# A change to a kernel

A Trainium2 kernel in raw Bass. Each change is traced through the code before it is run; then its result is given, and at the end why.

## The inputs

The reference program's inputs, by name, type and shape:

~~~text
x: float32 [8, 128, 512]
ctx_4096: float32 [8, 128, 512]
mask_BxSxS2_bk0: bool [8, 128, 128]
L0_xattn_position_bias: float32 [32, 128, 128]
L0_xattn_ln_weight: float32 [512]
L0_xattn_w_q: float32 [4096, 512]
L0_xattn_w_k: float32 [4096, 512]
L0_xattn_w_v: float32 [4096, 512]
L0_xattn_w_out: float32 [512, 4096]
L0_ffn_weight: float32 [512, 512]
L0_ffn_bias: float32 [512]
L0_ffn_gate_w: float32 [8, 512]
L0_ffn_in_channel_scale: float32 [8, 512]
L0_ffn_out_channel_scale: float32 [8, 512]
~~~

## The kernel

This version passes the check below. Parts that the changes do not touch are left out, as marked.

~~~python
from contextlib import ExitStack
import concourse.bass as bass
from concourse import mybir
F32 = mybir.dt.float32
F32R = mybir.dt.float32r
BF16 = mybir.dt.bfloat16
ALU = mybir.AluOpType
ACT = mybir.ActivationFunctionType
AX = mybir.AxisListType
P = 128
B = 8
D = 512
DC = D // P
NH = 32
HALF = B // 2
HT = HALF * P
VG = D // P
NG = NH // VG
NPAIR = NH // 2
NVG = NG // 2
E = 8
EPS = 1e-5
STACK = 64
# ... lines 24 to 28 left out
SLOT = {1: 0, 6: 1, 2: 2, 5: 3, 7: 4, 4: 5, 3: 6}
PART = {1: 0, 6: 1, 2: 1, 5: 2, 7: 2, 4: 3, 3: 3}
PARTS = (slice(0, 1), slice(1, 3), slice(3, 5), slice(5, 7))
# ... lines 32 to 35 left out
VALUES = [("V", g, t) for g in range(NVG) for t in range(HALF)]
KEYS = [("K", p) for p in range(NPAIR)]
QUERIES = [("Q", p) for p in range(NPAIR)]
def groups():
    order = KEYS[0:2]
    for g in range(NVG):
        k = 2 + 3 * g
        order = order + VALUES[4 * g:4 * g + 2] + KEYS[k:k + 1] + VALUES[4 * g + 2:4 * g + 4] + KEYS[k + 1:k + 3]
    return order + KEYS[14:] + QUERIES
# ... lines 45 to 51 stand in the diff
    def put(cycle, slot, *found):
        beside.setdefault((cycle, slot), []).extend(found)
    def weights_at(m):
        return at[KEYS[m]] if m < NPAIR else at[QUERIES[m - NPAIR]]
    for m in range(NPAIR + 2):
        k = weights_at(m)
        near = m > 0 and weights_at(m - 1) == k - 1
        if m:
            put(k, 4 if near else 1, ("WX", m + 1, 0))
        put(k, 6 if near else 5, ("WX", m + 1, 1))
        put(k + 1, 1, ("WX", m + 1, 2))
        if m <= NPAIR:
            put(k + 1, 0, ("WL", m + 2, 0))
        put(k + 1, 2, ("WX", m + 1, 3))
        if m <= NPAIR:
            put(k + 1, 2, ("WL", m + 2, 1))
# ... lines 68 to 130 left out
    def product(n, i):
        return [("P", n, i), (READ[i], n)] + ([("SAVE", n, READ[i])] if n < NKV and READ[i] in RESULT else [])
    steps = [("WARM",), ("WS", 0), *[("WX", 0, part) for part in range(4)], ("WL", 1, 0), ("WL", 1, 1), ("VL", 0), ("WS", 1),
             ("CX", 1), ("CX", 2), *product(0, 1), ("CT", "T3"), ("CT", "T1"), ("CX", 7), ("WX", 1, 0), *product(0, 2),
             *product(1, 1), ("CT", "T2"), ("CX", 6), ("P", 0, 7), ("CX", 5), *product(0, 6), ("CT", "T4"), ("CX", 3), ("CX", 4),
             *product(0, 5), *product(0, 7)[1:]]
    for k in range(at[QUERIES[1]] + 1):
# ... lines 138 to 144 left out
        for slot in range(7):
            if slot in new:
                steps += product(k, new[slot])
            if slot in old:
                steps += product(k - 1, old[slot])
            steps += beside.get((k, slot), [])
    def slot(j, early, middle, late, extra=()):
# ... lines 152 to 200 stand in the diff
    group_at = {group: n for n, group in enumerate(GROUPS)}
    def count(*kinds):
        found = [step for step in steps if step[0] in kinds]
        assert len(set(found)) == len(found)
        return {step: n + 1 for n, step in enumerate(found)}
    nth_product = {step[1:]: n for step, n in count("P").items()}
    assert len(nth_product) == 7 * len(GROUPS)
    nth_act_read = count("E1", "C11")
    nth_dve_read = count("E6", "E65", "C22", "C12", "C21")
    nth_out = {step[1:]: n for step, n in count("OUT").items()}
    nth_split = {step[1:]: n for step, n in count("WX").items()}
# ... lines 212 to 216 left out
    unit_at = {unit: j for j, unit in enumerate(UNITS)}
    with ExitStack() as ctx:
# ... lines 219 to 227 left out
        w_stage = sb("w_stage", [P, 8, 2 * P], F32)
        w_hi, w_lo = sb("w_hi", [P, 7, 2 * P], F32R), sb("w_lo", [P, 7, 2 * P], F32R)
        ring = sb("ring", [P, 3, 4, 512], F32)
        mask_neg = sb("mask_neg", [P, B, P], BF16)
        bias_raw = sb("bias_raw", [P, 2, P], F32)
# ... lines 233 to 240 left out
        logit_neg_max = sb("logit_neg_max", [P, B], F32)
# ... lines 242 to 248 left out
        x_hi, x_lo = sb("x_hi", [P, 7, 2, 512], F32R), sb("x_lo", [P, 7, 2, 512], F32R)
        k_first, v_first = sb("k_first", [P, 2, B * P], F32), sb("v_first", [P, B, 2 * P], F32)
        probs, probs_t = sb("probs", [P, 2, HALF, P], F32), sb("probs_t", [P, 2, HALF * P], F32)
        k_second, v_second = sb("k_second", [P, 2, B * P], F32), sb("v_second", [P, B, 2 * P], F32)
        o_hi, o_lo = sb("o_hi", [P, 2, B * P], F32R), sb("o_lo", [P, 2, B * P], F32R)
        wo_raw = sb("wo_raw", [P, 2, D], F32)
        wo_hi, wo_lo = sb("wo_hi", [P, 2, D], F32R), sb("wo_lo", [P, 2, D], F32R)
        ffn_bias_bc = sb("ffn_bias_bc", [P, D], F32)
        scales_raw = sb("scales_raw", [STACK, 2, D], F32)
        routing = sb("routing", [P, B, STACK], F32)
        gate_sb, exps = sb("gate_sb", [P, DC, E], F32), sb("exps", [P, B, E], F32)
        gap = sb("gap", [P, 12 * 256 - 3 * D - B * STACK - DC * E - B * E], F32)
        bias_mask = sb("bias_mask", [P, 2, HALF, P], F32)
        acc = sb("acc", [P, B, D], F32)
        k_tiles, v_tiles = [k_first, k_second], [v_first, v_second]
# ... lines 264 to 266 left out
        mask_words = early[:, 6, 0:B * P // 4].bitcast(mybir.dt.uint32)
        mask_u8 = early[:, 6, 0:B * P // 4].bitcast(mybir.dt.uint8).rearrange("p (b k) -> p b k", k=P)
        scaled_hi = x_hi[:, 0:4].rearrange("p b c t -> p b (c t)")
        scaled_lo = x_lo[:, 0:4].rearrange("p b c t -> p b (c t)")
        sign_w = x_hi[:, 4:6].rearrange("p b c t -> p (b c) t")
# ... lines 272 to 288 stand in the diff
        d_x, d_lnw, d_mask = [sem(f"d_x{n}") for n in range(4)], sem("d_lnw"), sem("d_mask")
        d_acc = sem("d_acc")
        d_k, d_v = [sem("d_k0"), sem("d_k1")], [sem("d_v0"), sem("d_v1")]
        d_bias, d_wo = [sem("d_bias0"), sem("d_bias1")], sem("d_wo")
        d_ffn_w, d_ffn_small, d_out = sem("d_ffn_w"), sem("d_ffn_small"), sem("d_out")
        pe_warm, pe_prod, pe_x, pe_s, pe_t = [sem(n) for n in ("pe_warm", "pe_prod", "pe_x", "pe_s", "pe_t")]
        pe_pv, pe_out, pe_nt, pe_gate, pe_rt = [sem(n) for n in ("pe_pv", "pe_out", "pe_nt", "pe_gate", "pe_rt")]
# ... lines 296 to 298 left out
        a_wo_hi = sem("a_wo_hi")
        a_nt, a_rexp, a_rt, a_os, a_yhi = sem("a_nt"), sem("a_rexp"), sem("a_rt"), sem("a_os"), sem("a_yhi")
# ... lines 301 to 303 left out
        v_chain, v_var, v_ms, v_sign = sem("v_chain"), sem("v_var"), sem("v_ms"), sem("v_sign")
        v_fvar, v_n, v_rmax, v_routing = sem("v_fvar"), sem("v_n"), sem("v_rmax"), sem("v_routing")
        v_y, v_ylo, v_prod, v_stats = sem("v_y"), sem("v_ylo"), sem("v_prod"), sem("v_stats")
        v_scales, v_last_res = sem("v_scales"), sem("v_last_res")
        v_vsum, v_vs4, v_xsum, v_res, v_start = sem("v_vsum"), sem("v_vs4"), sem("v_xsum"), sem("v_res"), sem("v_start")
        g_zero, g_ident, g_bm, g_wsum, g_wlo = sem("g_zero"), sem("g_ident"), sem("g_bm"), sem("g_wsum"), sem("g_wlo")
        g_wo_lo, g_xb, g_res, g_clear = sem("g_wo_lo"), sem("g_xb"), sem("g_res"), sem("g_clear")
# ... lines 311 to 316 stand in the diff
                    parts[step[0]](*step[1:])
        def banks_of(n):
            if n >= NKV + 2:
                return proj_bank
            return (proj_bank, out_bank, s_bank)[(n - NKV) % 3]
# ... lines 322 to 325 left out
        def weights_of(n):
            kind, *index = GROUPS[n]
            return index[0] + (NPAIR if kind == "Q" else 0)
        def group_with(m):
            return group_at[("K", m) if m < NPAIR else ("Q", m - NPAIR)]
        def low_done(m, part):
            if m < ON_POOL:
                return v_wlo, nth_split[m, part]
            return g_wlo, nth_split[m, part] - 4 * ON_POOL
# ... lines 335 to 344 left out
        def last_score(p):
            return max(unit_at[2 * p + k, half] for k in range(2) for half in range(2)) + 1
# ... lines 347 to 354 left out
        def _(sp):
            def pair_weights(m, row):
                w = wk if m < NPAIR else wq
                h = 2 * (m % NPAIR)
                if m and row == 0:
                    sp.wait_ge(*low_done(m - 1, 0))
                    sp.wait_ge(*low_done(m - 1, 1))
                    sp.wait_ge(g_wsum, 4 * m)
                elif m:
                    sp.wait_ge(*low_done(m - 1, 2))
                    sp.wait_ge(*low_done(m - 1, 3))
# ... lines 366 to 380 left out
            def save(n, name):
# ... lines 382 to 387 left out
                else:
                    pair, b = 2 * (2 * index[0] + i), j * HALF + index[1]
# ... lines 390 to 393 left out
            def mask_load():
# ... lines 395 to 397 left out
                sp.dma_start(lnw_bc, ln_w.rearrange("(a n) -> a n", a=1).to_broadcast([P, D])).then_inc(d_lnw, 16)
            def x_load(i):
                if i >= HALF:
                    sp.wait_ge(v_hs, i - HALF + 1)
                sp.dma_start(x_tiles[:, i % HALF], x[i]).then_inc(d_x[i % HALF], 16)
            def keys_and_values(p):
                if p >= NPAIR:
                    return
                saved(group_at["K", p])
                for t in range(HALF):
# ... lines 408 to 411 left out
                elif p == 1:
                    sp.wait_ge(pe_prod, max(last_of(n) for n in range(NKV)))
                else:
                    sp.wait_ge(pe_s, last_score(p - 2))
                sp.dma_start(k_tiles[p % 2][:], k_spill[p]).then_inc(d_k[p % 2], 16)
# ... lines 417 to 426 stand in the diff
                else:
                    sp.wait_ge(g_wo_lo, p)
                sp.dma_start(wo_raw[:], wo[p]).then_inc(d_wo, 16)
            def residual_load():
                sp.wait_ge(pe_x, B)
                for tiles in halves:
                    sp.dma_start(acc[:, tiles], x[tiles].rearrange("b t n -> t b n")).then_inc(d_acc, 16)
            def small_loads():
                sp.wait_ge(g_clear, 1)
                sp.dma_start(ffn_bias_bc[:], ffn_bias.rearrange("(a n) -> a n", a=1).to_broadcast([P, D])).then_inc(d_ffn_small, 16)
# ... lines 437 to 447 stand in the diff
                else:
# ... lines 449 to 455 stand in the diff
            pool.memset(ident[:], 0.0).then_inc(g_zero, 1)
            pool.wait_ge(g_zero, 1)
            pool.affine_select(out=ident[:], in_=ident[:], compare_op=ALU.not_equal, fill=1.0, base=0,
                               pattern=[[-1, P]], channel_multiplier=1).then_inc(g_ident, 1)
            def pair_sums(m):
                for row in range(2):
                    pool.wait_ge(d_w[row], 16 * (m + 1))
                pool.tensor_tensor(w_stage[:, 4], w_stage[:, 0], w_stage[:, 5], ALU.subtract).then_inc(g_wsum, 1)
                pool.wait_ge(g_wsum, 4 * m + 1)
                pool.tensor_tensor(w_stage[:, 1], w_stage[:, 6], w_stage[:, 4], ALU.subtract).then_inc(g_wsum, 1)
                pool.tensor_tensor(w_stage[:, 3], w_stage[:, 5], w_stage[:, 6], ALU.add).then_inc(g_wsum, 1)
                pool.wait_ge(g_wsum, 4 * m + 2)
                pool.tensor_tensor(w_stage[:, 7], w_stage[:, 2], w_stage[:, 1], ALU.subtract).then_inc(g_wsum, 1)
            def query_weights_low(m, part):
                if m < ON_POOL:
                    return
                hi, lo = split_tiles(m, part)
# ... lines 473 to 490 stand in the diff
                pool.memset(routing[:], 0.0).then_inc(g_clear, 1)
            def ffn_bias_on(i):
                if i == 0:
                    pool.wait_ge(d_ffn_small, 80)
                pool.wait_ge(v_n, i + 1)
                pool.tensor_tensor(acc[:, i, :], acc[:, i, :], ffn_bias_bc[:], ALU.add).then_inc(g_xb, 1)
            def last_sum(i):
# ... lines 498 to 501 left out
                pool.tensor_tensor(acc[:, i, :], acc[:, i, :], res_tiles[:, i % 2, :], ALU.add).then_inc(g_res, 1)
            walk({"WS": pair_sums, "WX": query_weights_low, "BM": bias_and_mask, "WO": output_weights_low, "SMALL": clear,
                  "NT": ffn_bias_on, "M": last_sum})
        @block.scalar
        def _(act):
            def first_read(n):
                act.wait_ge(pe_prod, nth_product[n, 1])
                if n >= 3 and n - 3 < NKV:
                    act.wait_ge(d_save[n % 3], 64 * (n // 3))
                elif n >= 3:
                    act.wait_ge(pe_s, last_score(n - 3 - NKV))
                act.activation(ring[:, n % 3, 0], banks_of(n)[0][:], ACT.Copy).then_inc(a_read, 1)
            def c11(n):
                act.wait_ge(pe_prod, nth_product[n, 2])
                act.activation(ring[:, n % 3, RESULT["C11"]], banks_of(n)[0][:], ACT.Copy).then_inc(a_read, 1)
            def weights_high(m, part):
                hi, _ = split_tiles(m, part)
                if part == 0:
                    act.wait_ge(d_w[0], 16 * (m + 1))
                else:
                    act.wait_ge(g_wsum, 4 * m + {1: 2, 2: 3, 3: 4}[part])
# ... lines 523 to 525 left out
                if before >= 0:
                    for i in SLOT:
                        if PART[i] == part:
                            act.wait_ge(pe_prod, nth_product[group_with(before), i])
                act.activation(hi, w_stage[:, STAGED[part]], ACT.Copy).then_inc(a_whi, 1)
            def values_high(g, i):
# ... lines 532 to 537 left out
                if g:
                    act.wait_ge(pe_prod, nth_product[group_at["V", g - 1, HALF - 1], i])
                act.activation(v_hi[:, SLOT[i]], V_SOURCE[i], ACT.Copy).then_inc(a_vhi, 1)
            def ctx_high(i):
# ... lines 542 to 545 left out
                act.activation(c_hi[:, SLOT[i]], CTX_SOURCE[i], ACT.Copy).then_inc(a_chi, 1)
# ... lines 547 to 555 left out
            def x_transposed(i):
# ... lines 557 to 560 left out
                act.activation(big_stage[:, 2 * half:2 * half + 2, :, t * P:(t + 1) * P].rearrange("p b c t -> p (b c) t"),
                               x_bank[i % 2][:].rearrange("p (c t) -> p c t", c=DC), ACT.Copy).then_inc(a_xt, 1)
            def x_high(i):
# ... lines 564 to 567 left out
                act.wait_ge(pe_prod, nth_product[group_at["V", NVG - 1, HALF - 1], i])
                act.activation(x_hi[:, SLOT[i]], X_SOURCE[i], ACT.Copy).then_inc(a_xhi, 1)
            def exponentials(j):
                act.wait_ge(v_max, j + 1)
                for b in range(HALF):
                    col = j % 2 * HALF + b
                    last = act.activation(probs[:, j % 2, b, :], probs[:, j % 2, b, :], ACT.Exp,
                                          bias=neg_max[:, col:col + 1], accum_out=row_sum[:, col:col + 1])
                last.then_inc(a_exp, 1)
            def transposed(j):
# ... lines 578 to 580 left out
                act.activation(probs_t[:, j % 2, :], t_bank[:], ACT.Copy).then_inc(a_pt, 1)
            def out_high(j):
                h, half = UNITS[j]
                act.wait_ge(pe_pv, j + 1)
                if h >= 2:
                    act.wait_ge(pe_out, max(nth_out[h // 2 - 1, half * HALF + b] for b in range(HALF)))
# ... lines 587 to 604 stand in the diff
                act.wait_ge(pe_rt, p + 1)
# ... lines 606 to 612 stand in the diff
                    act.wait_ge(v_y, 2 * p + k + 1)
                    act.activation(scaled_hi[:, 2 * k:2 * k + 2, toks], y_tiles[k].rearrange("p (c t) -> p c t", c=2),
                                   ACT.Copy).then_inc(a_yhi, 1)
            def out_scale(i):
                act.wait_ge(pe_os, i + 1)
                if i >= 4:
                    act.wait_ge(v_prod, i - 3)
                act.activation(out_scale_tiles[:, i % 4, :], out_bank[1][:], ACT.Copy).then_inc(a_os, 1)
            walk({"E1": first_read, "C11": c11, "WX": weights_high, "VX": values_high, "CX": ctx_high, "LN": layer_roots,
                  "RMS": rms_roots, "X": x_transposed, "XX": x_high, "EXP": exponentials, "T": transposed, "PV": out_high,
                  "WO": output_weights_high, "LN2": ffn_root, "TX": ffn_transposed, "G": router_exponentials,
                  "RTC": routing_transposed, "YL": scaled_high, "OS": out_scale})
        @block.vector
        def _(dve):
# ... lines 627 to 631 left out
            def e6(n):
                dve.wait_ge(pe_prod, nth_product[n, 6])
                dve.wait_ge(*read_done("E1", n))
                dve.tensor_tensor(ring[:, n % 3, 2], banks_of(n)[1][:], ring[:, n % 3, 0], ALU.add).then_inc(v_read, 1)
            def e65(n):
                dve.wait_ge(pe_prod, nth_product[n, 5])
                dve.tensor_tensor(ring[:, n % 3, 3], banks_of(n)[1][:], ring[:, n % 3, 0], ALU.add).then_inc(v_read, 1)
            def c22(n):
                dve.wait_ge(pe_prod, nth_product[n, 7])
                dve.wait_ge(*read_done("E65", n))
                dve.tensor_tensor(ring[:, n % 3, 3], banks_of(n)[0][:], ring[:, n % 3, 3], ALU.add).then_inc(v_read, 1)
            def c12(n):
                dve.wait_ge(pe_prod, nth_product[n, 3])
                dve.tensor_tensor(ring[:, n % 3, 0], banks_of(n)[1][:], ring[:, n % 3, 0], ALU.add).then_inc(v_read, 1)
            def c21(n):
                dve.wait_ge(pe_prod, nth_product[n, 4])
                dve.wait_ge(*read_done("E6", n))
                dve.tensor_tensor(ring[:, n % 3, 2], banks_of(n)[0][:], ring[:, n % 3, 2], ALU.add).then_inc(v_read, 1)
            def key_weights_low(m, part):
                if m >= ON_POOL:
                    return
                hi, lo = split_tiles(m, part)
                dve.wait_ge(a_whi, nth_split[m, part])
                dve.tensor_tensor(lo, w_stage[:, STAGED[part]], hi.bitcast(F32), ALU.subtract).then_inc(v_wlo, 1)
            def values_low(g, i):
                dve.wait_ge(a_vhi, nth_value_split[g, i])
                dve.tensor_tensor(v_lo[:, SLOT[i]], V_SOURCE[i], v_hi[:, SLOT[i]].bitcast(F32), ALU.subtract).then_inc(v_vlo, 1)
            def value_sums(g):
# ... lines 660 to 664 left out
                dve.tensor_tensor(big_stage[:, 2], big_stage[:, 0], big_stage[:, 2], ALU.subtract).then_inc(v_vsum, 1)
                dve.wait_ge(v_vsum, 3 * g + 2)
                dve.tensor_tensor(big_stage[:, 5], big_stage[:, 3], big_stage[:, 2], ALU.subtract).then_inc(v_vsum, 1)
            def value_last_sum(g):
                dve.wait_ge(v_vlo, nth_value_split[g, 5])
                dve.wait_ge(v_vsum, 3 * g + 3)
                dve.tensor_tensor(big_stage[:, 4], big_stage[:, 1], big_stage[:, 5], ALU.subtract).then_inc(v_vs4, 1)
            def ctx_sum(name):
                if name == "T3":
                    dve.wait_ge(d_ctx[2], 16)
                    dve.wait_ge(d_ctx[3], 16)
                    dve.tensor_tensor(c_sums[:, 0], c_raw[:, 3], c_raw[:, 2], ALU.subtract).then_inc(v_csum, 1)
                elif name == "T1":
                    dve.wait_ge(d_ctx[0], 16)
                    dve.tensor_tensor(c_sums[:, 1], c_raw[:, 2], c_raw[:, 0], ALU.subtract).then_inc(v_csum, 1)
# ... lines 680 to 703 left out
            def variances(half, ready):
                for i in range(B)[halves[half]]:
                    last = dve.bn_aggr(mean_var[:, i, :], stats[:, i, :])
                link(last)
                dve.tensor_scalar(var_eps[:, halves[half]], mean_var[:, halves[half], 1], EPS, None, ALU.add).then_inc(ready, 1)
            def input_statistics(half):
                for i in range(B)[halves[half]]:
                    dve.wait_ge(d_x[i % HALF], 16 * (half + 1))
                    last = dve.bn_stats(stats[:, i, :], x_tiles[:, i % HALF, :])
                link(last)
                variances(half, v_var)
            def mean_squares(half):
                tiles = halves[half]
# ... lines 717 to 721 left out
            def rms_reciprocals(half):
                dve.wait_ge(a_sqrt, ROOTS["rms", half])
                tiles = halves[half]
# ... lines 725 to 730 left out
            def normed(i):
                if i:
                    dve.wait_ge(v_h, i)
                dve.tensor_scalar(hs_tile, x_tiles[:, i % HALF, :], mean_var[:, i, 0:1], rstd[:, i:i + 1],
                                  ALU.subtract, ALU.mult).then_inc(v_hs, 1)
# ... lines 736 to 742 left out
            def x_low(i):
                dve.wait_ge(a_xhi, nth_x_split[i])
                dve.tensor_tensor(x_lo[:, SLOT[i]], X_SOURCE[i], x_hi[:, SLOT[i]].bitcast(F32), ALU.subtract).then_inc(v_xlo, 1)
            def residual(i):
                dve.wait_ge(d_acc, 16 * (i // HALF + 1))
# ... lines 748 to 750 left out
            def masks():
                dve.wait_ge(d_mask, 16)
                dve.tensor_scalar(mask_neg[:], mask_u8, -1.0, MASKED, ALU.add, ALU.mult).then_inc(v_mask, 1)
                dve.tensor_reduce(row_valid[:], mask_u8, axis=AX.X, op=ALU.max).then_inc(v_mask, 1)
            def scores(j):
                dve.wait_ge(pe_s, j + 1)
                dve.wait_ge(g_bm, j + 1)
# ... lines 758 to 762 left out
                dve.tensor_tensor(probs[:, j % 2], s_bank[j % 2][:].rearrange("p (b k) -> p b k", b=HALF),
                                  bias_mask[:, j % 2], ALU.add).then_inc(v_score, 1)
                dve.wait_ge(v_score, j + 1)
                dve.tensor_reduce(neg_max[:, halves[j % 2]], probs[:, j % 2], axis=AX.X, op=ALU.max, negate=True).then_inc(v_max, 1)
# ... lines 767 to 773 left out
            def out_low(j):
                h, half = UNITS[j]
                dve.wait_ge(a_ohi, j + 1)
                part = slice(half * HT, (half + 1) * HT)
                dve.tensor_tensor(o_lo[:, h % 2, part], o_bank[:], o_hi[:, h % 2, part].bitcast(F32),
                                  ALU.subtract).then_inc(v_olo, 1)
# ... lines 780 to 787 left out
            def signs(c):
                if c == 0:
                    dve.wait_ge(d_ffn_w, 16)
                    dve.wait_ge(pe_prod, 7 * len(GROUPS))
                    dve.wait_ge(pe_s, last_score(LAST - 2))
                link(dve.tensor_scalar(ffn_neg[:, c, :], ffn_raw[:, c, :], 0.0, None, ALU.is_lt))
                dve.scalar_tensor_tensor(out=sign_w[:, c, :], in0=ffn_raw[:, c, :], scalar=0.0, in1=ffn_neg[:, c, :],
                                         op0=ALU.is_gt, op1=ALU.subtract).then_inc(v_sign, 1)
            def ffn_statistics(b):
                dve.wait_ge(v_acc, nth_out[LAST, b])
                dve.bn_stats(stats[:, b, :], acc[:, b, :]).then_inc(v_stats, 1)
            def ffn_norms(half):
                dve.wait_ge(v_stats, (half + 1) * HALF)
                variances(half, v_fvar)
            def normal_tile(i):
                if i % HALF == 0:
                    tiles = halves[i // HALF]
# ... lines 805 to 811 stand in the diff
                                  ALU.subtract, ALU.mult).then_inc(v_n, 1)
            def split_scales():
                dve.wait_ge(d_ffn_small, 80)
                link(dve.tensor_copy(scales_split, scales_raw[:]))
                low = slice(32, 32 + E)
                dve.tensor_tensor(scales_split[low], scales_raw[low], scales_split[low].bitcast(F32),
                                  ALU.subtract).then_inc(v_scales, 1)
# ... lines 819 to 825 stand in the diff
                dve.wait_ge(a_rexp, p + 1)
                if p == 0:
                    dve.wait_ge(g_clear, 2)
                link(dve.reciprocal(exps_inv[:, pair], exps_sum[:, pair]))
                for i in (2 * p, 2 * p + 1):
                    high = routing[:, i, :].rearrange("p (a r) -> p a r", a=2)[:, :, 0:E]
                    last = dve.tensor_scalar(high.bitcast(F32R), exps[:, i, None, :].to_broadcast([P, 2, E]), exps_inv[:, i:i + 1],
                                             None, ALU.mult)
                link(last)
                for i in (2 * p, 2 * p + 1):
                    last = dve.scalar_tensor_tensor(out=routing[:, i, E:2 * E], in0=exps[:, i, :], scalar=exps_inv[:, i:i + 1],
                                                    in1=routing[:, i, 0:E], op0=ALU.mult, op1=ALU.subtract)
                last.then_inc(v_routing, 1)
            def scale_tiles(p):
                pair = slice(2 * p % 4, 2 * p % 4 + 2)
# ... lines 841 to 852 stand in the diff
                for k in range(2):
                    chunks = slice(2 * k, 2 * k + 2)
                    dve.wait_ge(a_yhi, 2 * p + k + 1)
                    dve.tensor_tensor(scaled_lo[:, chunks, toks], y_tiles[k].rearrange("p (c t) -> p c t", c=2),
                                      scaled_hi[:, chunks, toks].bitcast(F32), ALU.subtract).then_inc(v_ylo, 1)
            def scale_product(i):
# ... lines 859 to 862 left out
                dve.tensor_tensor(res_tiles[:, i % 2, :], proj_bank[i % 2][:], out_scale_tiles[:, i % 4, :],
                                  ALU.mult).then_inc(v_prod, 1)
                if i == B - 1:
                    dve.wait_ge(v_prod, B)
                    dve.wait_ge(g_xb, B)
                    dve.tensor_tensor(acc[:, i, :], acc[:, i, :], res_tiles[:, i % 2, :], ALU.add).then_inc(v_last_res, 1)
# ... lines 869 to 873 left out
                  "SCALES": split_scales, "G": logit_maxima, "ROUTE": route, "Y": scale_tiles, "YL": scaled_low, "M": scale_product})
        @block.tensor
        def _(pe):
            freed = {}
            def take(bank_tensor):
                if bank_tensor.name in freed:
                    pe.wait_ge(*freed[bank_tensor.name])
                return bank_tensor
            def read_by(bank_tensor, semaphore, value):
                freed[bank_tensor.name] = (semaphore, value)
            def both(pair, *index):
                return pair[0][index], pair[1][index]
            everything = slice(None)
            def three(to, pairs, done, first=True):
                for n, ((left_hi, left_lo), (right_hi, right_lo)) in enumerate(pairs):
                    pe.matmul(to[:], left_hi, right_hi, start=first and n == 0, stop=False, skip_group_check=True)
                    pe.matmul(to[:], left_lo, right_hi, start=False, stop=False, skip_group_check=True)
                    last = pe.matmul(to[:], left_hi, right_lo, start=False, stop=n == len(pairs) - 1, skip_group_check=True)
                last.then_inc(done, 1)
            def product(n, i):
                kind, *index = GROUPS[n]
                to = take(banks_of(n)[0 if i in FIRST_BANK else 1])
                acts, ready = ((x_hi, x_lo), (v_xlo, nth_x_split[i])) if kind == "Q" else ((c_hi, c_lo), ctx_low_done(i))
                if n in (0, NKV):
                    pe.wait_ge(*ready)
                if kind == "V":
                    if index[1] == 0:
                        pe.wait_ge(v_vlo, nth_value_split[index[0], i])
                    toks = slice(index[1] * P, (index[1] + 1) * P)
                    pairs = [(both(acts, everything, SLOT[i], c, toks), both((v_hi, v_lo), everything, SLOT[i], c)) for c in range(2)]
                else:
                    m = weights_of(n)
                    pe.wait_ge(*low_done(m, PART[i]))
                    weights = split_tiles(m, PART[i])
                    slot = SLOT[i] - PARTS[PART[i]].start
                    pairs = [(both(weights, everything, slot, slice(c * P, (c + 1) * P)), both(acts, everything, SLOT[i], c))
                             for c in range(2)]
                three(to, pairs, pe_prod, i in STARTS)
                read_by(to, *read_done(READ[i], n))
            def warm_up():
                pe.wait_ge(g_ident, 1)
                for _ in range(WARM_UP):
                    last = pe.transpose(s_bank[0][:, 0:P], ident[:], ident[:])
                last.then_inc(pe_warm, 1)
                pe.wait_ge(pe_warm, 1)
            def transpose_tile(to, tile, done):
                for c in range(DC):
                    last = pe.transpose(to[:, c * P:(c + 1) * P], tile[:, c * P:(c + 1) * P], ident[:])
                last.then_inc(done, 1)
# ... lines 923 to 926 left out
            def score(j):
# ... lines 928 to 934 left out
                for b in range(HALF):
                    keys = k_tiles[p % 2][:, i, half * HT + b * P:half * HT + (b + 1) * P]
                    last = pe.matmul(to[:, b * P:(b + 1) * P], queries[:, b * P:(b + 1) * P], keys, start=True, stop=True)
                last.then_inc(pe_s, 1)
                read_by(to, v_score, j + 1)
            def transpose_probs(j):
                pe.wait_ge(v_probs, j + 1)
                to = take(t_bank)
                for b in range(HALF):
                    last = pe.transpose(to[:, b * P:(b + 1) * P], probs[:, j % 2, b, :], ident[:])
                last.then_inc(pe_t, 1)
                read_by(to, a_pt, j + 1)
            def probs_times_values(j):
                h, half = UNITS[j]
# ... lines 949 to 951 left out
                to = take(o_bank)
                for b in range(HALF):
                    last = pe.matmul(to[:, b * P:(b + 1) * P], v_tiles[p % 2][:, half * HALF + b, i * P:(i + 1) * P],
                                     probs_t[:, j % 2, b * P:(b + 1) * P], start=True, stop=True)
                last.then_inc(pe_pv, 1)
# ... lines 957 to 977 stand in the diff
                        last = pe.matmul(to[:, i % 2 * E:i % 2 * E + E], nt_tiles[:, i % 4, c * P:(c + 1) * P], gate_sb[:, c, :],
                                         start=c == 0, stop=c == DC - 1)
                last.then_inc(pe_gate, 1)
# ... lines 981 to 987 stand in the diff
                read_by(to, a_rt, p + 1)
            def routed_scales(p):
                pe.wait_ge(a_rt, p + 1)
# ... lines 991 to 997 stand in the diff
                    last.then_inc(pe_scale, 1)
                    read_by(to, v_y, 2 * p + k + 1)
            def routed_out_scale(i):
                to = take(out_bank[1])
                pe.matmul(to[:], routing_t[:, i // 2 % 2, i % 2 * P:(i % 2 + 1) * P], scales_split[:, 1, :], start=True,
                          stop=True).then_inc(pe_os, 1)
                read_by(to, a_os, i + 1)
            def ffn_product(i):
                if i == 0:
                    pe.wait_ge(v_sign, DC)
                to = take(proj_bank[i % 2])
                toks = slice(i * P, (i + 1) * P)
                for c in range(DC):
# ... lines 1011 to 1013 left out
                    last = pe.matmul(to[:], scaled_lo[:, c, toks], sign_w[:, c, :], start=False, stop=c == DC - 1)
                last.then_inc(pe_ffn, 1)
# ... lines 1016 to 1048 left out
~~~

## The check

Each version is built for the chip and then run in the instruction-level simulator with its race detector on. The run must end, and the outputs must be finite and agree with the reference within bounds. A version can fail by a data race, a semaphore race, a deadlock, NaN or inf, wrong values, a read of memory that it has not written, or a refusal by the build. The simulator fills memory that was never written with NaN and refuses most reads of bytes that still belong to an earlier tile.

## Change 1, to the kernel above

~~~diff
--- before.py
+++ after.py
@@ -45,7 +45,11 @@
 GROUPS = groups()
 NKV = 2 * NPAIR
 LAST = NPAIR - 1
-UNITS = [(h, half) for h in range(NH - 2) for half in range(2)] + [(NH - 2, 0), (NH - 1, 0), (NH - 2, 1), (NH - 1, 1)]
+SPLIT = NH - 4
+UNITS = [(h, half) for h in range(SPLIT) for half in range(2)] + [(h, half) for half in range(2) for h in range(SPLIT, NH)]
+BIASES = list(range(SPLIT)) + 2 * list(range(SPLIT, NH))
+def bias_of(j):
+    return j // 2 if j < 2 * SPLIT else j - SPLIT
 def schedule():
     at = {group: n for n, group in enumerate(GROUPS)}
     beside = {}
@@ -152,49 +156,49 @@
         nxt = [("S", j + 1), ("EXP", j + 1)] if j + 1 < len(UNITS) else []
         norm = [("N", j + 1)] if j + 1 < len(UNITS) else []
         bias = [("BM", j + 2)] if j + 2 < len(UNITS) else []
-        load = [("BL", (j + 5) // 2)] if j % 2 and (j + 5) // 2 < NH else []
+        load = []
+        if 2 <= bias_of(j + 2) < len(BIASES) - 2 and bias_of(j + 2) != bias_of(j + 3):
+            load = [("BL", bias_of(j + 2) + 2)]
         return [*nxt, *early, *bias, *load, ("T", j), *middle, *norm, *extra, ("PV", j), *late]
     def outs(p, *which):
         return [("OUT", p, b) for b in which]
     q = at[QUERIES[0]]
-    for p in range(NPAIR):
+    for p in range(SPLIT // 2):
         j = 4 * p
         n = q + p + 2
-        has = n < len(GROUPS)
-        prod = {i: product(n, i) if has else [] for i in SLOT}
+        prod = {i: product(n, i) for i in SLOT}
         m = NPAIR + p + 2
-        def split(*parts):
-            return [("WX", m, part) for part in parts] if has else []
+        load, sums = [], []
+        if n + 1 < len(GROUPS):
+            load = [("WL", m + 1, 0), ("WL", m + 1, 1)]
+            sums = [("WS", m + 1), ("WX", m + 1, 0)]
         if p == 0:
             first = q + 1
-            steps += slot(j, product(first, 7) + prod[1], product(first, 3), [], [*split(2)])
-            steps += slot(j + 1, prod[6] + product(first, 4), prod[2], [("WO", p)], [*split(3)])
-        elif p < LAST:
-            o = p - 1
-            steps += slot(j, outs(o, 3, 4), prod[1], outs(o, 5), [*split(1)])
-            steps += slot(j + 1, outs(o, 6) + prod[6], outs(o, 7), prod[2] + [("WO", p)], [*split(2, 3)])
-        if p < LAST:
-            load = [("WL", m + 1, 0), ("WL", m + 1, 1)] if n + 1 < len(GROUPS) else []
-            sums = [("WS", m + 1), ("WX", m + 1, 0)] if n + 1 < len(GROUPS) else []
-            steps += slot(j + 2, prod[5] + prod[7], prod[3], [], [("WOL", p + 1), *load])
-            steps += slot(j + 3, prod[4] + outs(p, 0), outs(p, 1), outs(p, 2), [("KV", p + 2), *sums])
+            steps += slot(j, product(first, 7) + prod[1], product(first, 3), [], [("WX", m, 2)])
+            steps += slot(j + 1, prod[6] + product(first, 4), prod[2], [("WO", p)], [("WX", m, 3)])
         else:
             o = p - 1
-            steps += [("SIGN", c) for c in range(2)]
-            steps += slot(j, outs(o, 3, 4), outs(o, 5), [], [("SIGN", 2)])
-            steps += slot(j + 1, outs(o, 6), outs(o, 7), [("WO", p)], [("SIGN", 3), ("SCALES",)])
-            steps += slot(j + 2, outs(p, 0), outs(p, 1), [])
-            steps += [("ST", 0), ("ST", 1)]
-            steps += slot(j + 3, outs(p, 2), outs(p, 3), [])
-            steps += [("ST", 2), ("ST", 3), ("LN2", 0)]
-    p = LAST
-    steps += [("NT", 0), ("NT", 1), ("OUT", p, 4), ("ST", 4), ("TX", 0), ("TX", 1), ("NT", 2), ("NT", 3), ("OUT", p, 5),
-              ("G", 0), ("ST", 5), ("TX", 2), ("TX", 3), ("ROUTE", 0), ("OUT", p, 6), ("RT", 0), ("RTC", 0), ("ST", 6), ("G", 1),
-              ("R", 0), ("ROUTE", 1), ("RTC", 1), ("Y", 0), ("OUT", p, 7), ("YL", 0), ("RT", 1), ("ST", 7), ("R", 1), ("OS", 0),
-              ("LN2", 1), ("NT", 4), ("NT", 5), ("Y", 1), ("NT", 6), ("NT", 7), ("M", 0), ("OS", 1), ("M", 1), ("TX", 4), ("TX", 5),
-              ("YL", 1), ("G", 2), ("ROUTE", 2), ("TX", 6), ("TX", 7), ("OS", 2), ("M", 2), ("RT", 2), ("RTC", 2), ("G", 3), ("R", 2),
-              ("OS", 3), ("Y", 2), ("YL", 2), ("ROUTE", 3), ("M", 3), ("OS", 4), ("M", 4), ("RT", 3), ("RTC", 3), ("OS", 5), ("R", 3),
-              ("Y", 3), ("YL", 3), ("M", 5), ("OS", 6), ("M", 6), ("OS", 7), ("M", 7)]
+            steps += slot(j, outs(o, 3, 4), prod[1], outs(o, 5), [("WX", m, 1)])
+            steps += slot(j + 1, outs(o, 6) + prod[6], outs(o, 7), prod[2] + [("WO", p)], [("WX", m, 2), ("WX", m, 3)])
+        steps += slot(j + 2, prod[5] + prod[7], prod[3], [], [("WOL", p + 1), *load])
+        steps += slot(j + 3, prod[4] + outs(p, 0), outs(p, 1), outs(p, 2), [("KV", p + 2), *sums])
+    j = 2 * SPLIT
+    a, b, c = SPLIT // 2 - 1, SPLIT // 2, SPLIT // 2 + 1
+    steps += [("FW",)]
+    steps += slot(j, outs(a, 3), outs(a, 4), [], [("WO", b), ("SIGN", 0), ("WOL", c)])
+    steps += slot(j + 1, [], outs(a, 5), [], [("SIGN", 1), ("WO", c)])
+    steps += slot(j + 2, outs(b, 0), outs(b, 1, 2, 3), [], [("SIGN", 2)])
+    steps += slot(j + 3, outs(a, 6), outs(a, 7), [], [("SIGN", 3), ("SCALES",)])
+    steps += slot(j + 4, [], outs(c, 0, 1), [], [])
+    steps += slot(j + 5, outs(c, 2), outs(c, 3), [], [("ST", 0), ("ST", 1)])
+    steps += slot(j + 6, outs(b, 4, 5) + [("ST", 2), ("ST", 3), ("LN2", 0)], outs(b, 6, 7), [("NT", 2), ("NT", 3)], [("NT", 0), ("NT", 1)])
+    steps += slot(j + 7, [("TX", 0), ("TX", 1)], [("TX", 2), ("TX", 3)], [("G", 0), ("G", 1)])
+    steps += [*outs(c, 4), ("ST", 4), ("ROUTE", 0), *outs(c, 5), ("RT", 0), ("RTC", 0), ("ST", 5), ("ROUTE", 1), *outs(c, 6), ("ST", 6),
+              ("R", 0), ("RT", 1), ("RTC", 1), *outs(c, 7), ("ST", 7), ("LN2", 1), ("Y", 0), ("R", 1), ("YL", 0), ("OS", 0), ("OS", 1),
+              ("NT", 4), ("NT", 5), ("M", 0), ("TX", 4), ("TX", 5), ("Y", 1), ("NT", 6), ("NT", 7), ("M", 1), ("G", 2), ("YL", 1),
+              ("TX", 6), ("TX", 7), ("ROUTE", 2), ("OS", 2), ("M", 2), ("G", 3), ("RT", 2), ("RTC", 2), ("ROUTE", 3), ("OS", 3), ("R", 2),
+              ("M", 3), ("RT", 3), ("RTC", 3), ("Y", 2), ("YL", 2), ("OS", 4), ("R", 3), ("OS", 5), ("M", 4), ("Y", 3), ("YL", 3), ("M", 5),
+              ("OS", 6), ("M", 6), ("OS", 7), ("M", 7)]
     return steps
 def xattn_ffn(nc, x, ctx_t, mask, pos_bias, ln_w, wq, wk, wv, wo, ffn_w, ffn_bias, gate_t, scales, out):
     steps = schedule()
@@ -272,17 +276,16 @@
         routing_t = x_hi[0:STACK, 6, 0].rearrange("p (a t) -> p a t", a=2)
         scales_split = x_lo[0:STACK, 4]
         ffn_raw = w_stage[:].rearrange("p (c h) t -> p c (h t)", h=2)
-        y_tiles = [w_stage[:, 2 * k:2 * k + 2].rearrange("p h t -> p (h t)") for k in range(2)]
-        res_tiles = w_stage[:, 4:8].rearrange("p (r h) t -> p r (h t)", h=2)
+        nt_tiles = ffn_raw
+        y_tiles = [wo_raw[:, k] for k in range(2)]
+        res_tiles = k_first[:, 0].rearrange("p (r n) -> p r n", r=2)
         ffn_neg = ring[:, (NKV + LAST - 2) % 3]
-        n_tiles = ring[:, (NKV + LAST - 1) % 3]
-        nt_tiles = k_first[:].rearrange("p h (r n) -> p (h r) n", r=2)
+        n_tiles = ffn_neg
         out_scale_tiles = v_first[:].rearrange("p (i r) n -> p i (r n)", r=2)
         proj_bank = [bank("proj0"), bank("proj1")]
         out_bank = [bank("out0"), bank("out1")]
         s_bank = [bank("s0"), bank("s1")]
         t_bank, o_bank = bank("t"), bank("o")
-        in_scale_bank = [o_bank, s_bank[1]]
         x_bank = [t_bank, o_bank]
         d_w, d_big, d_ctx = [sem("d_w0"), sem("d_w1")], sem("d_big"), [sem(f"d_ctx{n}") for n in range(4)]
         d_save = [sem(f"d_save{n}") for n in range(3)]
@@ -311,6 +314,20 @@
         ON_POOL = NPAIR + 3
         halves = [slice(0, HALF), slice(HALF, B)]
         ROOTS = {("ln", 0): 1, ("rms", 0): 2, ("ln", 1): 3, ("rms", 1): 4, ("ffn", 0): 5, ("ffn", 1): 6}
+        def output_tiles(p):
+            if p == SPLIT // 2:
+                return [tiles[:, 0:4].rearrange("p (k a) t -> p k (a t)", a=2) for tiles in (w_hi, w_lo)]
+            if p == SPLIT // 2 + 1:
+                return x_lo[:, 5], x_lo[:, 6]
+            return wo_hi[:], wo_lo[:]
+        def ffn_bank(i):
+            return proj_bank[i % 2] if i < HALF else s_bank[i % 2]
+        def gate_bank(p):
+            return proj_bank[p] if p < 2 else t_bank
+        def routing_bank(p):
+            return proj_bank[p] if p < 2 else s_bank[0]
+        def in_scale_bank(p, k):
+            return proj_bank[k] if p < 2 else (o_bank, s_bank[1])[k]
         def walk(parts):
             for step in steps:
                 if step[0] in parts:
@@ -417,10 +434,10 @@
                 if p >= 2:
                     sp.wait_ge(pe_pv, last_score(p - 2))
                 sp.dma_start(v_tiles[p % 2][:], v_spill[p]).then_inc(d_v[p % 2], 16)
-            def bias_load(h):
-                if h >= 2:
-                    sp.wait_ge(g_bm, max(unit_at[h - 2, half] for half in range(2)) + 1)
-                sp.dma_start(bias_raw[:, h % 2], pos_bias[h]).then_inc(d_bias[h % 2], 16)
+            def bias_load(i):
+                if i >= 2:
+                    sp.wait_ge(g_bm, max(j for j in range(len(UNITS)) if bias_of(j) == i - 2) + 1)
+                sp.dma_start(bias_raw[:, i % 2], pos_bias[BIASES[i]]).then_inc(d_bias[i % 2], 16)
             def output_weights(p):
                 if p == 0:
                     sp.wait_ge(pe_prod, max(last_of(n) for n in range(NKV)))
@@ -437,11 +454,10 @@
                 for row in (0, E, 32):
                     sp.dma_start(scales_raw[row:row + E], scales).then_inc(d_ffn_small, 16)
                 sp.dma_start(gate_sb[:], gate_t).then_inc(d_ffn_small, 16)
-            def ffn_weights(c):
-                if c == 0:
-                    for part in range(4):
-                        sp.wait_ge(*low_done(2 * NPAIR - 1, part))
-                    sp.dma_start(ffn_raw, ffn_w).then_inc(d_ffn_w, 16)
+            def ffn_weights():
+                for part in range(4):
+                    sp.wait_ge(*low_done(2 * NPAIR - 1, part))
+                sp.dma_start(ffn_raw, ffn_w).then_inc(d_ffn_w, 16)
             def store(i):
                 if i < B - 1:
                     sp.wait_ge(g_res, i + 1)
@@ -449,7 +465,7 @@
                     sp.wait_ge(v_last_res, 1)
                 sp.dma_start(out[i], acc[:, i, :]).then_inc(d_out, 16)
             walk({"WL": pair_weights, "VL": value_weights, "SAVE": save, "ML": mask_load, "XL": x_load, "KV": keys_and_values,
-                  "BL": bias_load, "WOL": output_weights, "AL": residual_load, "SMALL": small_loads, "SIGN": ffn_weights, "M": store})
+                  "BL": bias_load, "WOL": output_weights, "AL": residual_load, "SMALL": small_loads, "FW": ffn_weights, "M": store})
             sp.wait_ge(d_out, 16 * B)
         @block.gpsimd
         def _(pool):
@@ -473,18 +489,19 @@
                 pool.wait_ge(a_whi, nth_split[m, part])
                 pool.tensor_tensor(lo, w_stage[:, STAGED[part]], hi.bitcast(F32), ALU.subtract).then_inc(g_wlo, 1)
             def bias_and_mask(j):
-                h, half = UNITS[j]
-                pool.wait_ge(d_bias[h % 2], 16 * (h // 2 + 1))
+                half, i = UNITS[j][1], bias_of(j)
+                pool.wait_ge(d_bias[i % 2], 16 * (i // 2 + 1))
                 if j < 2:
                     pool.wait_ge(v_mask, 2)
                     pool.wait_ge(pe_prod, last_of(group_with(NPAIR - 1)))
                 else:
                     pool.wait_ge(v_score, j - 1)
-                pool.tensor_tensor(bias_mask[:, j % 2], bias_raw[:, h % 2][:, None, :].to_broadcast([P, HALF, P]),
+                pool.tensor_tensor(bias_mask[:, j % 2], bias_raw[:, i % 2][:, None, :].to_broadcast([P, HALF, P]),
                                    mask_neg[:, halves[half], :], ALU.add).then_inc(g_bm, 1)
             def output_weights_low(p):
+                hi, lo = output_tiles(p)
                 pool.wait_ge(a_wo_hi, p + 1)
-                pool.tensor_tensor(wo_lo[:], wo_raw[:], wo_hi[:].bitcast(F32), ALU.subtract).then_inc(g_wo_lo, 1)
+                pool.tensor_tensor(lo, wo_raw[:], hi.bitcast(F32), ALU.subtract).then_inc(g_wo_lo, 1)
             def clear():
                 pool.wait_ge(pe_prod, max(last_of(n) for n in range(NKV)))
                 pool.memset(scales_raw[:], 0.0).then_inc(g_clear, 1)
@@ -587,18 +604,20 @@
                 act.activation(o_hi[:, h % 2, half * HT:(half + 1) * HT], o_bank[:], ACT.Copy).then_inc(a_ohi, 1)
             def output_weights_high(p):
                 act.wait_ge(d_wo, 16 * (p + 1))
-                if p:
+                if p >= SPLIT // 2:
+                    act.wait_ge(pe_prod, 7 * len(GROUPS))
+                elif p:
                     act.wait_ge(pe_out, max(nth_out[p - 1, b] for b in range(B)))
-                act.activation(wo_hi[:], wo_raw[:], ACT.Copy).then_inc(a_wo_hi, 1)
+                act.activation(output_tiles(p)[0], wo_raw[:], ACT.Copy).then_inc(a_wo_hi, 1)
             def ffn_transposed(i):
                 act.wait_ge(pe_nt, i + 1)
                 if i >= 4:
                     act.wait_ge(v_y, 2 * (i // 2 - 1))
-                act.activation(nt_tiles[:, i % 4, :], s_bank[i % 2][:], ACT.Copy).then_inc(a_nt, 1)
+                act.activation(nt_tiles[:, i % 4, :], ffn_bank(i)[:], ACT.Copy).then_inc(a_nt, 1)
             def router_exponentials(p):
                 act.wait_ge(v_rmax, p + 1)
                 for i in (2 * p, 2 * p + 1):
-                    last = act.activation(exps[:, i, :], t_bank[:, i % 2 * E:i % 2 * E + E], ACT.Exp,
+                    last = act.activation(exps[:, i, :], gate_bank(p)[:, i % 2 * E:i % 2 * E + E], ACT.Exp,
                                           bias=logit_neg_max[:, i:i + 1], accum_out=exps_sum[:, i:i + 1])
                 last.then_inc(a_rexp, 1)
             def routing_transposed(p):
@@ -606,7 +625,7 @@
                 if p >= 2:
                     act.wait_ge(pe_scale, 2 * (p - 1))
                     act.wait_ge(pe_os, 2 * (p - 1))
-                act.activation(routing_t[:, p % 2, :], s_bank[0][0:STACK, 0:2 * P], ACT.Copy).then_inc(a_rt, 1)
+                act.activation(routing_t[:, p % 2, :], routing_bank(p)[0:STACK, 0:2 * P], ACT.Copy).then_inc(a_rt, 1)
             def scaled_high(p):
                 toks = slice(2 * p * P, 2 * (p + 1) * P)
                 for k in range(2):
@@ -805,7 +824,7 @@
                     dve.wait_ge(a_sqrt, ROOTS["ffn", i // HALF])
                     link(dve.reciprocal(rstd[:, tiles], std[:, tiles]))
                 if i < 4:
-                    dve.wait_ge(pe_s, last_score(LAST - 1))
+                    dve.wait_ge(v_sign, DC)
                 else:
                     dve.wait_ge(pe_nt, i - 3)
                 dve.tensor_scalar(n_tiles[:, i % 4, :], acc[:, i, :], mean_var[:, i, 0:1], rstd[:, i:i + 1],
@@ -819,7 +838,7 @@
             def logit_maxima(p):
                 pair = slice(2 * p, 2 * p + 2)
                 dve.wait_ge(pe_gate, p + 1)
-                dve.tensor_reduce(logit_neg_max[:, pair], t_bank[:, 0:2 * E].rearrange("p (t e) -> p t e", t=2), axis=AX.X,
+                dve.tensor_reduce(logit_neg_max[:, pair], gate_bank(p)[:, 0:2 * E].rearrange("p (t e) -> p t e", t=2), axis=AX.X,
                                   op=ALU.max, negate=True).then_inc(v_rmax, 1)
             def route(p):
                 pair = slice(2 * p, 2 * p + 2)
@@ -841,12 +860,12 @@
                 for k in range(2):
                     dve.wait_ge(pe_scale, 2 * p + k + 1)
                     if p == 0:
-                        dve.wait_ge(v_sign, DC)
+                        dve.wait_ge(g_wo_lo, NPAIR)
                     else:
                         dve.wait_ge(v_ylo, 2 * p - 1 + k)
                     nt_pair = nt_tiles[:, pair, :].rearrange("p r (c t) -> p c r t", c=DC)[:, 2 * k:2 * k + 2]
                     dve.tensor_tensor(y_tiles[k].rearrange("p (c r t) -> p c r t", c=2, r=2),
-                                      in_scale_bank[k][:].rearrange("p (c r t) -> p c r t", c=2, r=2), nt_pair,
+                                      in_scale_bank(p, k)[:].rearrange("p (c r t) -> p c r t", c=2, r=2), nt_pair,
                                       ALU.mult).then_inc(v_y, 1)
             def scaled_low(p):
                 toks = slice(2 * p * P, 2 * (p + 1) * P)
@@ -957,21 +976,22 @@
                 read_by(to, v_olo, j + 1)
             def output(p, b):
                 n = nth_out[p, b]
+                tiles = output_tiles(p)
                 pe.wait_ge(g_wo_lo, p + 1)
                 pe.wait_ge(v_olo, max(unit_at[2 * p + k, b // HALF] for k in range(2)) + 1)
                 to = take(out_bank[n % 2])
                 toks = slice(b * P, (b + 1) * P)
-                three(to, [(both((o_hi, o_lo), everything, k, toks), both((wo_hi, wo_lo), everything, k, everything))
+                three(to, [(both((o_hi, o_lo), everything, k, toks), both(tiles, everything, k, everything))
                            for k in range(2)], pe_out)
                 read_by(to, v_acc, n)
             def ffn_transpose(i):
                 pe.wait_ge(v_n, i + 1)
-                transpose_tile(take(s_bank[i % 2]), n_tiles[:, i % 4, :], pe_nt)
-                read_by(s_bank[i % 2], a_nt, i + 1)
+                transpose_tile(take(ffn_bank(i)), n_tiles[:, i % 4, :], pe_nt)
+                read_by(ffn_bank(i), a_nt, i + 1)
             def router(p):
                 if p == 0:
                     pe.wait_ge(d_ffn_small, 80)
-                to = take(t_bank)
+                to = take(gate_bank(p))
                 for i in (2 * p, 2 * p + 1):
                     pe.wait_ge(a_nt, i + 1)
                     for c in range(DC):
@@ -981,7 +1001,7 @@
                 read_by(to, a_rexp, p + 1)
             def transpose_routing(p):
                 pe.wait_ge(v_routing, p + 1)
-                to = take(s_bank[0])
+                to = take(routing_bank(p))
                 for i in (2 * p, 2 * p + 1):
                     last = pe.transpose(to[0:STACK, i % 2 * P:(i % 2 + 1) * P], routing[:, i, :], ident[:])
                 last.then_inc(pe_rt, 1)
@@ -991,7 +1011,7 @@
                 if p == 0:
                     pe.wait_ge(v_scales, 1)
                 for k in range(2):
-                    to = take(in_scale_bank[k])
+                    to = take(in_scale_bank(p, k))
                     for c in (2 * k, 2 * k + 1):
                         last = pe.matmul(to[:, c % 2 * 2 * P:(c % 2 + 1) * 2 * P], scales_split[:, 0, c * P:(c + 1) * P],
                                          routing_t[:, p % 2, :], start=True, stop=True)
~~~

### Trace

**Step 1. Hunks in order.**
- `SPLIT = NH - 4` is 28. `UNITS` reorders the last eight units; `BIASES` and `bias_of` are new.
- `slot` gets a new rule for issuing `("BL", ...)`, and the tail schedule is rewritten with a new `("FW",)` step.
- `nt_tiles`, `y_tiles`, `res_tiles` and `n_tiles` move to `w_stage`, `wo_raw`, `k_first` and ring slot 0. The fixed `in_scale_bank` goes.
- New functions: `output_tiles`, `ffn_bank`, `gate_bank`, `routing_bank`, `in_scale_bank(p, k)`.
- `bias_load` and `bias_and_mask` are indexed by position in `BIASES`; they touch `bias_raw`, `d_bias`, `g_bm`.
- `ffn_weights` loses its `c == 0` test and follows `FW`.
- `wo` splitting uses `output_tiles`. The tail's ScalarE, VectorE and TensorE helpers use the new banks, and `normal_tile` and `scale_tiles` get new waits.

**Step 2. UNITS and the bias numbers.** Units 0..55 are heads 0..27 with two halves each. Units 56..59 are (28,0), (29,0), (30,0), (31,0); units 60..63 are the same heads with half 1. `BIASES` has 28 + 8 = 36 entries. `bias_of(55)` = 27, `bias_of(56)` = 28, `bias_of(60)` = 32 (head 28 again), `bias_of(63)` = 35. Heads and indices agree.

**Step 3. Which loads are issued?** Old rule: `load = [("BL", (j + 5) // 2)] if j % 2 and (j + 5) // 2 < NH else []`. It gave BL 3 at j = 1, BL 4 at j = 3, up to BL 31 at j = 57. The old slots therefore supplied 3..31, and 0, 1, 2 must come from unprinted schedule lines, which the diff does not alter.

New rule: `if 2 <= bias_of(j + 2) < len(BIASES) - 2 and bias_of(j + 2) != bias_of(j + 3)`, with load `bias_of(j + 2) + 2`.
- j = 0: `bias_of(2)` = 1, none.
- j = 1: `bias_of(3)` = 1 and `bias_of(4)` = 2. They differ, but `2 <= 1` is false, so none.
- j = 2: `bias_of(4)` = `bias_of(5)` = 2, none.
- j = 3: `bias_of(5)` = 2, `bias_of(6)` = 3: BL 4.
- j = 5: `bias_of(7)` = 3, `bias_of(8)` = 4: BL 5.
- j = 53: `bias_of(55)` = 27: BL 29. j = 54: `bias_of(56)` = 28, next 29: BL 30. j = 59: `bias_of(61)` = 33: BL 35. j = 60: 34 is not below 34, none.

The slots now supply 4..35. BL 3 is gone from slot 1, and no other changed line emits it.

**Step 4. Could BL 3 stand in the unprinted lines?** Lines 138 to 144 are left out, but they are the same in both versions. Had they held BL 3, the old version would have loaded head 3 twice, and `d_bias[1]` would have run 16 ahead of each later wait `16 * (h // 2 + 1)`. Head 5's add, waiting for 48, could then start on the counts of BL 1 and two BL 3s, before its own load. The old version passes with the race detector on, so BL 3 is not there.

**Step 5. What does the missing load do?** `bias_and_mask(j)` runs on the pool queue in step order: `pool.wait_ge(d_bias[i % 2], 16 * (i // 2 + 1))`.
- BM 0, 1: i = 0, `d_bias[0]` >= 16, from BL 0.
- BM 2, 3: i = 1, `d_bias[1]` >= 16, from BL 1.
- BM 4, 5: i = 2, `d_bias[0]` >= 32, from BL 2. `g_bm` reaches 6.
- BM 6: i = 3, `d_bias[1]` >= 32. Only BL 1 has incremented it, so it stands at 16.

The next DMA on `d_bias[1]` is BL 5, and its `bias_load(5)` first runs `sp.wait_ge(g_bm, max(j ... if bias_of(j) == 3) + 1)`. The units with bias 3 are 6 and 7, so the wait is for 8. `g_bm` is incremented only in `bias_and_mask`, and the pool is blocked in BM 6 with `g_bm` = 6. SP waits for pool and pool waits for SP.

Could BL 4 release it? It waits for `g_bm` >= 6, which is met, but it increments `d_bias[0]`. Nothing else increments `d_bias[1]`. The cycle is certain on every schedule: VectorE's `scores(6)` then stops at `dve.wait_ge(g_bm, j + 1)` for 7, and the later stages stop behind it.

**Step 6. Anything sooner?** Units 0..5 use the ordinary path. `output_tiles(p)` returns `wo_hi[:]` and `wo_lo[:]` for p < 14, as before. For p = 14 the `w_hi` and `w_lo` slices rearrange `[P, 4, 256]` to `[P, 2, 512]`; for p = 15, `x_lo[:, 5]` and `x_lo[:, 6]` are `[P, 2, 512]` F32R. Shapes and types match `wo_hi` and `wo_lo`, so building these operands raises no refusal. No SBUF tensor grows and the number of banks is unchanged.

**Step 7. Context reuse in the tail.** Does unit 58 (head 30) overwrite `o_hi[:, 0]` half 0 before pair 14 is read? `out_high` waits for outs 0..3 of pair 14, and slot 58 puts them in `early` and `middle`, before `("PV", 58)`. Unit 60 needs pair 13's outs 4..7, which end in slot 59. Unit 62 needs pair 14's outs 4..7, which stand before its PV. These close.

**Step 8. Tail aliases.** `nt_tiles` overlays `ffn_raw`; its first write follows `v_n`, and `normal_tile` waits for `v_sign` >= DC, so the sign reads are over. `n_tiles` equals `ffn_neg`, closed by the same wait. `y_tiles` on `wo_raw` waits for `g_wo_lo` >= 16, after the last split. `w_hi` and `x_lo` are overwritten only after `act.wait_ge(pe_prod, 7 * len(GROUPS))`. `res_tiles` on `k_first` is written by VectorE long after it waited for all the scores. Some waits inside `scale_product` are left out, but they lie far beyond the stop.

**Step 9. Weighing.** The tail shows no printed fault, and it is not reached. The lower bound 2 in the new load rule drops the load of bias 3, so pool waits for `d_bias[1]` = 32 while SP waits for `g_bm` = 8. This is met at unit 6, on every schedule. The forecast is a deadlock.

Verdict before the run: it deadlocks (chance of passing: 4 in 100).

### Result

The version deadlocked.

~~~text
DeadlockException: Deadlock detected!
simulate(): machine quiescent with 25 timeline(s) still parked — deadlock:
  core 0 I-1027: parked on SemWait { wait: SyncWait { sync_type: semaphore, id: 122, ant_name: Some("d_bias1"), wait_mode: sem_ge_imm, wait_value: Some(32), wait_reg: None }, receive_overhead_ns: 8 }
  core 0 I-2120: parked on SemWait { wait: SyncWait { sync_type: semaphore, id: 163, ant_name: Some("v_max"), wait_mode: sem_ge_imm, wait_value: Some(7), wait_reg: None }, receive_overhead_ns: 8 }
  core 0 I-4116: parked on SemWait { wait: SyncWait { sync_type: semaphore, id: 191, ant_name: Some("g_bm"), wait_mode: sem_ge_imm, wait_value: Some(7), wait_reg: None }, receive_overhead_ns: 11 }
  core 0 I-520: parked on SemWait { wait: SyncWait { sync_type: semaphore, id: 191, ant_name: Some("g_bm"), wait_mode: sem_ge_imm, wait_value: Some(8), wait_reg: None }, receive_overhead_ns: 0 }
  core 0 I-7783: parked on SemWait { wait: SyncWait { sync_type: semaphore, id: 193, ant_name: Some("g_wlo"), wait_mode: sem_ge_imm, wait_value: Some(2), wait_reg: None }, receive_overhead_ns: 29 }
[cut]
~~~

## Trying a fix

Steps 3 to 5 found the fault: I-1027 is BM 6 waiting for d_bias1 at 32, I-520 is BL 5 waiting for g_bm at 8, and BL 3 is missing. The lower bound must be 1. The printed list is cut. Two wait cycles lie beyond it, if PE likely maps RT, R and M to the transpose, scale and product helpers. R 0 leaves proj_bank[1] to Y 0, so RT 1 waits there before OUT (15, 7), which ST 7 needs ahead of Y 0. R 1 leaves proj_bank[0] to Y 1, while VectorE's M 0, ahead of Y 1, needs PE's M 0 in that bank. RT 1 can take s_bank[0]; R 1 can take o_bank and t_bank, as perhaps s_bank[1] would stop NT 5. Moving banks keeps the new step order.

~~~diff
--- before.py
+++ after.py
@@ -158,5 +158,5 @@
         bias = [("BM", j + 2)] if j + 2 < len(UNITS) else []
         load = []
-        if 2 <= bias_of(j + 2) < len(BIASES) - 2 and bias_of(j + 2) != bias_of(j + 3):
+        if 1 <= bias_of(j + 2) < len(BIASES) - 2 and bias_of(j + 2) != bias_of(j + 3):
             load = [("BL", bias_of(j + 2) + 2)]
         return [*nxt, *early, *bias, *load, ("T", j), *middle, *norm, *extra, ("PV", j), *late]
@@ -326,7 +326,7 @@
             return proj_bank[p] if p < 2 else t_bank
         def routing_bank(p):
-            return proj_bank[p] if p < 2 else s_bank[0]
+            return proj_bank[0] if p == 0 else s_bank[0]
         def in_scale_bank(p, k):
-            return proj_bank[k] if p < 2 else (o_bank, s_bank[1])[k]
+            return proj_bank[k] if p == 0 else (o_bank, t_bank)[k]
         def walk(parts):
             for step in steps:
~~~

Slot 1 now issues BL 3 once, and the slots supply 3 to 35 in order. RT 1 waits only for score readers, and M 0 only for Y 0. G 2 takes t_bank after Y 1, which precedes it on VectorE; R 2 follows G 3. The bank count is unchanged. The risk lies in left-out waits of the accumulation into acc and of scale_product, which may still assume the old order of pairs. The printed chains close, so a pass is somewhat likely. Chance of passing: 70 in 100.

The patched version passed the check.

The run confirms the three edits together; none was tested alone, and no chip ran it. They cure the reported cycle and keep the change's order; the two tail cycles were never run. The pairing with PE's walk was guessed. "s_bank[1] would stop NT 5" is unproven: TX 5 takes `s_bank[1]`, and the claim fails if the product for M 0 is queued ahead of TX 5, as in the printed steps. "RT 1 waits only for score readers": it also waits for `v_routing`. "M 0 only for Y 0": the first product also waits for `v_sign`. G 2 now shares `t_bank` with R 1.

## Why change 1 failed

The first trips of a rewritten rule decide the case. The removed rule in `slot` gave BL 3 at j = 1, where `bias_of(3)` is 1; the new lower bound rejects it. By the code's waits, a chip would hang too; no order of execution avoids it.

A TensorE `take` must not wait on a read that itself needs the work that takes the bank, or work queued on TensorE after it. With `routing_bank(1)` as `proj_bank[1]`, RT 1 waits for `v_y` 2, set by Y 0. Y 0 stands after `("ST", 7)`, which needs `outs(c, 7)`, queued on TensorE behind RT 1. With `proj_bank` for `p < 2`, R 1 marks `proj_bank[0]` with `(v_y, 3)`, set by Y 1, while VectorE's M 0, ahead of Y 1, reads a product that takes that bank. Neither cycle was run, and both rest on unprinted walk entries. Before the change, `in_scale_bank = [o_bank, s_bank[1]]` and transposes in `s_bank[0]` kept these reads off `proj_bank`.

The trace in hindsight. Steps 3 and 5 decided it, and both hold; the counts 16 and 6 follow from the code, not from the message.

One clause of Step 9 is false: "The tail shows no printed fault". RT 1 takes `proj_bank[1]`, which R 0 left marked `(v_y, 2)`, and the product for M 0 takes `proj_bank[0]`, which R 1 left marked `(v_y, 3)`. Both are further deadlocks if the unprinted walk entries follow the printed step order; they were not run, and the patched version has neither. Step 8 checked SBUF aliases but not the tail's bank order.

Step 4 inferred the unprinted lines 68 to 130 and 138 to 144 from the passing version; the result confirms that no BL 3 stands there. The `ST` entry of VectorE's walk and the whole of TensorE's walk are unprinted, so the place of each product on TensorE is inferred.

To carry over. When a rule that issues loads is rewritten, list every index it emits at the first trips and compare with the old list. When PSUM banks are reassigned in a hand-ordered schedule, check that the read each `take` waits on needs neither the work that takes the bank nor anything queued after it on the same engine.
